# A change to a kernel

A Trainium2 kernel in raw Bass. Each change is traced through the code before it is run; then its result is given, and at the end why.

## The inputs

The reference program's inputs, by name, type and shape:

~~~text
x: float32 [8, 256, 1024]
ctx_4096: float32 [8, 256, 1024]
L0_attn_Wq: float32 [1024, 1024]
L0_attn_Wk: float32 [256, 1024]
L0_attn_Wv: float32 [256, 1024]
L0_attn_Wo: float32 [1024, 1024]
L0_ffn_weight: float32 [1024, 1024]
L0_ffn_bias: float32 [1024]
L0_ffn_centroids: float32 [64, 1024]
L0_ffn_assignments: int32 [1024]
~~~

## The kernel

This version passes the check below. Parts that the changes do not touch are left out, as marked.

~~~python
from contextlib import ExitStack
import concourse.bass as bass
from concourse import mybir
ALU = mybir.AluOpType
ACT = mybir.ActivationFunctionType
AX = mybir.AxisListType
F32 = mybir.dt.float32
I32 = mybir.dt.int32
BF16 = mybir.dt.bfloat16
P = 128
B, S, D = 8, 256, 1024
H, HKV, HD = 32, 8, 32
REP = H // HKV
KT_ = D // P
NT = S // P
NG = HKV // 4
WG = 6 * P
QG = S // 32
KEEP = 128
LO = KEEP // 32
NC = 64
SCALE = float(HD) ** -0.5
# ... lines 23 to 28 left out
COUNTS = 4
# ... lines 30 to 32 left out
for _g in range(LO, QG):
    HOFF.append(HOFF[-1] + 4 * width(_g))
def attention_jobs():
    jobs = []
    for G in range(NG):
        for qg in range(LO):
            jobs += [("pT", G, qg, 0), ("o", G, qg)]
        jobs.append(("flag", G))
        for qg in range(LO, QG):
# ... lines 42 to 79 stand in the diff
        def sb(name, shape, dt=F32):
            return st.enter_context(nc.sbuf_tensor(name, shape, dt))
        def sem(name):
            return st.enter_context(nc.semaphore(name))
        wqkv_sb = sb("wqkv_sb", [P, KT_, D + 2 * HKV * HD])
        wo_sb = sb("wo_sb", [P, KT_, D])
        wf_sb = sb("wf_sb", [P, KT_, D])
        cent_sb = sb("cent_sb", [P, KT_, NC])
        cos_sin = sb("cos_sin", [P, 2, S])
        mask_sb = sb("mask_sb", [P, 3 * P + 32])
        ident, rotate, spread = (mask_sb[:, j * P:(j + 1) * P] for j in range(3))
# ... lines 91 to 96 left out
        bias_sb = sb("bias_sb", [P, KT_])
# ... lines 98 to 102 left out
        xT = sb("xT", [P, KT_, S])
        oT = sb("oT", [P, KT_, S])
        qT = sb("qT", [P, NG, QG, REP * 32])
        kT = sb("kT", [P, NG, S])
        v_sb = sb("v_sb", [P, NT, HKV * HD])
        q_raw = sb("q_raw", [P, 2, 2 * S])
        q_sin = sb("q_sin", [P, 2 * S])
# ... lines 110 to 135 left out
        x1 = sb("x1", [P, NT, D])
        nT = sb("nT", [P, KT_, P])
# ... lines 138 to 142 left out
        picked = sb("picked", [P, NT])
        gate = sb("gate", [P, 2, NC])
# ... lines 145 to 150 left out
        quad = st.enter_context(nc.psum_tensor("quad", [P, 4, 512], F32))
        acc1 = [st.enter_context(nc.psum_tensor(f"acc1_{j}", [P, 512], F32)) for j in range(2)]
        acc2 = [st.enter_context(nc.psum_tensor(f"acc2_{j}", [P, 512], F32)) for j in range(2)]
        tables_in, wqkv_in, wo_in, wf_in, consts_ready = map(sem, ("tables_in", "wqkv_in", "wo_in", "wf_in", "consts_ready"))
# ... lines 155 to 160 left out
        var2, rstd2, xn2, ln2_step = sem("var2"), sem("rstd2"), sem("xn2"), sem("ln2_step")
        q_cos_ready, qk_ready = sem("q_cos_ready"), sem("qk_ready")
        s_full, s_free, s_stats = sem("s_full"), sem("s_free"), sem("s_stats")
        var_s, sd_ready = sem("var_s"), sem("sd_ready")
        bmax_ready, e_ready, p_ready, fail_ready, exact_done = map(
            sem, ("bmax_ready", "e_ready", "p_ready", "fail_ready", "exact_done"))
# ... lines 167 to 169 left out
        passed = sem("passed")
        fin_sel, fin_pe, fin_step, rows_ready, fix_in, fix_step, fix_out, cluster_ready, assign_in = map(
# ... lines 172 to 180 stand in the diff
        base_last = base_loop + (B - 2) * N2
# ... lines 182 to 188 stand in the diff
                return
            eng.wait_ge(s, v)
        def settle(eng):
            eng.sem_inc(passed, 1)
        class Turn:
            def wait_free(self, eng):
                wait(eng, self.free, self.b, self.per, self.n)
            def wait_read(self, eng):
                wait(eng, self.free, self.b, self.per, self.n + 1)
            def wait_full(self, eng):
                wait(eng, self.full, self.b, self.per, self.n + 1)
        class Attn(Turn):
            def __init__(self, b, *job):
                j, self.n = at1[job]
                self.b, self.per = b, N1
                self.ps, self.full, self.free = acc1[j], full1[j], free1[j]
        class Dense(Turn):
            def __init__(self, kind, b, *job):
                at = seqs[kind].index(job)
                if kind == "loop":
                    at += base_loop
                    self.b, self.per, self.n = b - 1, N2 // 2, at // 2
                else:
                    at += base[kind]
                    self.b, self.per, self.n = 0, 0, at // 2
                j = at % 2
                self.ps, self.full, self.free = acc2[j], full2[j], free2[j]
        def upper_group(b, G, qg):
            return b, 8 * G + qg - LO
        def lower_group(b, G, k):
            return b, 8 * G + LO + k
        def s_tiles(qg):
            o = HOFF[qg - LO]
            return s_sb[:, o:o + 4 * width(qg)].rearrange("p (i w) -> p i w", i=4)
        def parts(qg):
# ... lines 224 to 250 stand in the diff
                wait(sp, xn1, b, NT, 0)
                sp.dma_start(x_sb[:, :, :], x[b].rearrange("(t p) d -> p t d", p=P)).then_inc(x_in, 16)
            def load_next(b):
                sp.dma_start(ctxT_sb, ctx_t[b].rearrange("(k p) s -> p k s", p=P)).then_inc(ctxT_in, 16)
                wait(sp, o_out, b, 16 * NT, 0)
                sp.dma_start(x1[:, :, :], x[b].rearrange("(t p) d -> p t d", p=P)).then_inc(xres_in, 16)
            def layers_of(kind, b, pb):
                Dense(kind, b, "sim", -1, NT - 1).wait_full(sp)
                sp.dma_start(ctxv_sb, ctx_kv[pb].rearrange("(t p) d -> p t d", p=P)).then_inc(ctxv_in, 16)
                for t in range(NT):
                    Dense(kind, b, "ctx", -1, t, 1).wait_read(sp)
                    sp.dma_start(x2_dram[pb, t * P:(t + 1) * P, :], x1[:, t, :]).then_inc(x2_out, 16)
                for t in range(NT):
                    Dense(kind, b, "dense", -1, t, 1).wait_read(sp)
                    sp.dma_start(out[pb, t * P:(t + 1) * P, :], x1[:, t, :]).then_inc(o_out, 16)
# ... lines 266 to 287 left out
            sp.wait_ge(x2_out, 16 * NT * B)
            sp.wait_ge(o_out, 16 * NT * B)
        @block.tensor
        def _(pe):
            def begin(turn):
                turn.wait_free(pe)
                return turn
            def product(dst, lhs, rhs, steps=KT_):
                for k in range(steps):
                    mm = pe.matmul(dst, lhs(k), rhs(k), start=(k == 0), stop=(k == steps - 1))
                return mm
            def tile_T(turn, h):
                begin(turn)
# ... lines 301 to 340 stand in the diff
                w = width(qg)
                for i in range(4):
                    r = slice(32 * i, 32 * i + 32)
                    pe.matmul(quad[:, i, 0:w], qT[r, G, qg, :], kT[r, G, 0:w], start=True, stop=False, skip_group_check=True)
                for i in range(4):
                    r = slice(32 * i, 32 * i + 32)
                    mm = pe.matmul(quad[:, i, w - 32:w], spread[r, :], future[r, :],
                                   start=False, stop=True, skip_group_check=True)
                mm.then_inc(s_full, 1)
            def upper_scores(b, G, qg):
                if qg == LO:
                    wait(pe, qk_ready, b, 6, 3 * G + 3)
                scores(upper_group(b, G, qg), G, qg)
            def weights_T(b, G, qg):
# ... lines 355 to 360 left out
                for kb, rows in parts(qg):
                    turn = begin(Attn(b, "pT", G, qg, kb))
                    settle(pe)
                    for i in range(4):
                        o = i * w + kb * P
                        mm = pe.transpose(turn.ps[0:rows, i * P:(i + 1) * P], e_sb[:, qg % 2, o:o + rows], ident)
                    mm.then_inc(turn.full, 1)
            def values(b, G, qg):
                turn = begin(Attn(b, "o", G, qg))
                Attn(b, "pT", G, qg, len(parts(qg)) - 1).wait_read(pe)
                settle(pe)
                for i in range(4):
                    kv = 4 * G + i
                    for kb, rows in parts(qg):
                        pe.matmul(turn.ps[32 * i:32 * i + 32, 0:P], v_sb[0:rows, kb, kv * HD:(kv + 1) * HD],
                                  pT_sb[0:rows, kb, i * P:(i + 1) * P], start=(kb == 0), stop=True, skip_group_check=True)
                wait(pe, p_ready, b, 16, 8 * G + qg + 1)
                for i in range(4):
# ... lines 379 to 400 stand in the diff
                product(turn.ps[:, 0:S], lambda k: nT[:, k, :], lambda k: ctxT_sb[:, k, :]).then_inc(turn.full, 1)
            def context(kind, b, db, c):
# ... lines 403 to 405 left out
                for h in range(2):
                    turn = begin(Dense(kind, b, "ctx", -1, c, h))
# ... lines 408 to 433 stand in the diff
                        weights_T(b, G, k)
                        values(b, G, k)
                    turn = begin(Attn(b, "flag", G))
                    wait(pe, fail_ready, b, NG, G + 1)
                    pe.matmul(turn.ps[0:1, 0:16], ones[:, 0:1], fail[:, :], start=True, stop=True).then_inc(turn.full, 1)
                    for qg in range(LO, QG):
                        pieces(table, kind, b, G, qg)
# ... lines 441 to 443 left out
                        elif kind != "last":
                            upper_scores(b + 1, 0, qg)
# ... lines 446 to 463 stand in the diff
            pe.wait_ge(fin_sel, 1)
            pe.matmul(quad[0:NC, 0, 0:1], hits[:, :], ones[:, 0:1], start=True, stop=True).then_inc(fin_pe, 1)
            pe.wait_ge(cluster_ready, 1)
            for h in range(2):
                mm = pe.matmul(quad[:, h + 1, :], e_sb[0:NC, 0, 0:P], one_hot[:, h * 512:(h + 1) * 512], start=True, stop=True)
            mm.then_inc(fin_pe, 1)
        @block.vector
        def _(dve):
# ... lines 472 to 475 left out
                def start(self, b, k=0):
                    self.b, self.k = b, k
# ... lines 478 to 495 left out
            def layer_norm(b, n, per, src, link, var_sem, rstd_sem, xn_sem, xn_free):
                link.start(b, 2 * n)
                for h in range(2):
                    ins = v.bn_stats(stats[:, 6 * h:6 * h + 6], src[:, h * 512:(h + 1) * 512])
                link(ins, apart=True)
                link(v.bn_aggr(mv[:, :], stats[:, :]))
                v.tensor_scalar(veps[:, :], mv[:, 1:2], EPS, None, ALU.add).then_inc(var_sem, 1)
# ... lines 503 to 505 left out
                v.tensor_scalar(xn[:, :], src, mv[:, 0:1], rstd[:, 0:1], ALU.subtract, ALU.mult).then_inc(xn_sem, 1)
            def ln1(b, t, xn_free):
                if t == 0:
                    wait(dve, x_in, b, 16, 16)
# ... lines 510 to 531 stand in the diff
                for qg in range(LO, QG):
                    pb, n = upper_group(b, G, qg)
                    wait(dve, s_free, pb, 16, n + 1)
                    ins = v.tensor_reduce(nmax[:, qg, :], s_tiles(qg), AX.X, ALU.max, negate=True)
                c1(ins)
                v.tensor_scalar(bmax[:, LO:, :], nmax[:, LO:, :], SCALE, None, ALU.mult).then_inc(bmax_ready, 1)
                wait(dve, s_stats, b, 32 * NG, 32 * G + 32)
# ... lines 539 to 544 left out
            def first_threshold(b, G):
                wait(dve, sd_ready, b, NG, G + 1)
# ... lines 547 to 597 left out
            def select(b, G):
                last = (COUNTS - 1) % 2
                v.tensor_copy(cand[:, :, 0:1], tq[:, last, :].rearrange("p (n o) -> p n o", o=1))
                c1(v.tensor_scalar(tmp[:, 0, :], dq[:, last, :], -1.0, (WIN - 1) / 2, ALU.mult, ALU.add))
                c1(v.tensor_tensor(pick[:, :, :], iota8[:, :, :],
                                   tmp[:, 0, :].rearrange("p (n o) -> p n o", o=1).to_broadcast([P, 16, WIN]), ALU.is_equal))
                for m in range(2):
                    c1(v.tensor_tensor(prod[:, :, :], pick[:, :, :], cand[:, :, m:m + WIN], ALU.mult))
                    c1(v.tensor_reduce(thr[:, m, :], prod[:, :, :], AX.X, ALU.add))
                v.tensor_tensor(fail[:, :], thr[:, 0, :], thr[:, 1, :], ALU.is_equal).then_inc(fail_ready, 1)
# ... lines 608 to 633 left out
            def lower_max(b, G, k):
                pb, n = lower_group(b, G, k)
                wait(dve, s_full, pb, 16, n + 1)
                c1(v.tensor_reduce(nmax[:, k, :], quad[:, :, 0:width(k)], AX.X, ALU.max, negate=True))
                v.tensor_scalar(bmax[:, k, :], nmax[:, k, :], SCALE, None, ALU.mult).then_inc(bmax_ready, 1)
            def lower_inverse(b, G, k):
                pb, n = lower_group(b, G, k)
                wait(dve, s_free, pb, 16, n + 1)
                v.reciprocal(rinv[:, k % 2, :], rsum[:, k % 2, :]).then_inc(p_ready, 1)
            def masked(b, G, qg):
                w = width(qg)
                wait(dve, e_ready, b, 8, 4 * G + qg - LO + 1)
                for i in range(4):
                    n = 4 * (qg - LO) + i
                    e = e_sb[:, qg % 2, i * w:(i + 1) * w]
                    ins = v.scalar_tensor_tensor(e, tile(n), thr[:, 0, n:n + 1], e, ALU.is_ge, ALU.mult,
                                                 accum_out=rsum[:, qg % 2, i:i + 1])
                c1(ins)
                v.reciprocal(rinv[:, qg % 2, :], rsum[:, qg % 2, :]).then_inc(p_ready, 1)
            def head_out(b, G, qg):
                turn = Attn(b, "o", G, qg)
                turn.wait_full(dve)
                c1(v.tensor_copy(o_scale[:, :], turn.ps[:, P:2 * P]))
# ... lines 657 to 678 stand in the diff
            def context(kind, b, db, c):
                for h in range(2):
                    turn = Dense(kind, b, "ctx", -1, c, h)
                    turn.wait_full(dve)
                    xs = x1[:, c, h * 512:(h + 1) * 512]
                    v.tensor_tensor(xs, turn.ps[:, :], xs, ALU.add).then_inc(turn.free, 1)
                turn.wait_read(dve)
            def gate_pick(kind, b, db, t):
                turn = Dense(kind, b, "cent", -1, t)
# ... lines 688 to 756 stand in the diff
            v.tensor_scalar(one_hot, assign_sb, cluster_id[0:NC, :], None, ALU.is_equal).then_inc(fin_sel, 1)
# ... lines 758 to 760 left out
            v.tensor_scalar(e_sb[0:NC, 0, 0:P], ones[0:NC, :], small[0:NC, 0:1], None, ALU.mult).then_inc(cluster_ready, 1)
            dve.wait_ge(fin_pe, 2)
            v.tensor_copy(row_on, quad[:, 1:3, :])
            v.tensor_scalar(row_off, quad[:, 1:3, :], -1.0, 1.0, ALU.mult, ALU.add).then_inc(fin_step, 1)
            dve.wait_ge(fin_step, 2)
            v.tensor_reduce(flag_f[:, 0:1], row_off[0:1, :, :], AX.XY, ALU.add).then_inc(fin_step, 1)
# ... lines 767 to 769 left out
        def _(act):
            s = nc.scalar
# ... lines 772 to 793 stand in the diff
                wait(act, s_full, pb, 16, n + 1)
                s.activation(s_tiles(qg), quad[:, :, 0:width(qg)], ACT.Copy).then_inc(s_free, 1)
            def upper_stats(b, G, qg):
                pb, n = upper_group(b, G, qg)
                wait(act, s_free, pb, 16, n + 1)
                for n in range(4 * (qg - LO), 4 * (qg - LO) + 4):
                    m = 32 * qg
                    src = s_tiles(qg)[:, n % 4, 0:m]
                    for a, func in enumerate((ACT.Copy, ACT.Square)):
                        step_n = 32 * G + 2 * n + a
                        wait(act, s_stats, b, 32 * NG, step_n - 1)
                        s.activation(act_junk[:, step_n % 2, 0:m], src, func,
# ... lines 806 to 812 stand in the diff
                elif qg == LO:
                    wait(act, exact_done, b, NG, G + 1)
                for i in range(4):
                    src = quad[:, i, 0:w] if lower else s_tiles(qg)[:, i, :]
                    dst = e_sb[:, qg % 2, i * w:(i + 1) * w]
                    if lower:
                        ins = s.activation(dst, src, ACT.Exp, bias=bmax[:, qg, i:i + 1], scale=SCALE,
                                           accum_out=rsum[:, qg % 2, i:i + 1])
                    else:
                        ins = s.activation(dst, src, ACT.Exp, bias=bmax[:, qg, i:i + 1], scale=SCALE)
                ins.then_inc(s_free if lower else e_ready, 1)
# ... lines 824 to 868 stand in the diff
                upper_stats(0, 0, qg)
            body("first", 0)
            with act.Fori(1, B - 1) as b:
                body("loop", b)
# ... lines 873 to 932 stand in the diff
            body("last", B - 1)
            body("tail", B)
            pool.wait_ge(x2_out, 32 * B)
            pool.wait_ge(o_out, 16 * NT * B)
            pool.wait_ge(rows_ready, 1)
            rows_off = pool.value_load(flag_i[0:1, 0:1])
            with pool.If(rows_off > 0):
                with pool.Fori(0, B * NT) as n:
# ... lines 941 to 944 left out
                    g.tensor_tensor(fix_b, fix_b, wo_sb[:, 1, :], ALU.mult).then_inc(fix_step, 1)
# ... lines 946 to 962 left out
    wo = np.ascontiguousarray(np.asarray(inputs["L0_attn_Wo"]).T[order])
    wf = np.ascontiguousarray(np.asarray(inputs["L0_ffn_weight"]).T)
    cent = np.ascontiguousarray(np.asarray(inputs["L0_ffn_centroids"]).T)
# ... lines 966 to 987 left out
        qg = LO + n // 4
# ... lines 989 to 999 left out
    args = [nc.dram_tensor(f"in_{k}", a.shape, mybir.dt.from_np(a.dtype), kind="ExternalInput").ap() for k, a in arrays.items()]
# ... lines 1001 to 1005 left out
~~~

## The check

Each version is built for the chip and then run in the instruction-level simulator with its race detector on. The run must end, and the outputs must be finite and agree with the reference within bounds. A version can fail by a data race, a semaphore race, a deadlock, NaN or inf, wrong values, a read of memory that it has not written, or a refusal by the build. The simulator fills memory that was never written with NaN and refuses most reads of bytes that still belong to an earlier tile.

## Change 1, to the kernel above

~~~diff
--- before.py
+++ after.py
@@ -42,38 +42,33 @@
             jobs += [("pT", G, qg, 0), ("pT", G, qg, 1), ("o", G, qg)]
     assert len(jobs) % 2 == 0
     return jobs
-def projection_jobs(G, db):
-    return [("q", db, G, 0), ("q", db, G, 1), ("rot", db, G, 0), ("kv", db, G), ("rot", db, G, 1), ("rot", db, G, 2)]
-def normed_jobs(db):
-    return [("xT", db, t, h) for t in range(NT) for h in range(2)]
-def body_jobs(before, after):
-    q1, q0 = projection_jobs(1, 0), projection_jobs(0, 1)
+STEPS = {
+    (0, 0): [("wo", -1, 0, 0), ("wo", -1, 0, 1), ("wo", -1, 1, 0)],
+    (0, 1): [("wo", -1, 1, 1), ("ln2", -1, 0), ("q", 0, 1, 0)],
+    (0, 2): [("nT", -1, 0), ("q", 0, 1, 1), ("rot", 0, 1, 0), ("sim", -1, 0), ("ln2", -1, 1)],
+    (0, 3): [("kv", 0, 1), ("nT", -1, 1), ("sim", -1, 1), ("rot", 0, 1, 1), ("rot", 0, 1, 2)],
+    (0, 4): [("ctx", -1, 0)],
+    (0, 5): [("ctx", -1, 1), ("ln1", 1, 0)],
+    (0, 6): [("xT", 1, 0), ("ln1", 1, 1)],
+    (0, 7): [("xT", 1, 1), ("ln2", -1, 2)],
+    (1, 0): [("q", 1, 0, 0), ("mT", -1, 0), ("q", 1, 0, 1), ("rot", 1, 0, 0), ("cent", -1, 0)],
+    (1, 1): [("kv", 1, 0), ("rot", 1, 0, 1), ("rot", 1, 0, 2)],
+    (1, 2): [("dense", -1, 0, 0), ("ln2", -1, 3)],
+    (1, 3): [("dense", -1, 0, 1)],
+    (1, 4): [("mT", -1, 1), ("cent", -1, 1), ("dense", -1, 1, 0)],
+    (1, 5): [("dense", -1, 1, 1)],
+}
+PROLOGUE = [("xT", 0, 0), ("xT", 0, 1), ("q", 0, 0, 0), ("q", 0, 0, 1), ("rot", 0, 0, 0), ("kv", 0, 0), ("rot", 0, 0, 1), ("rot", 0, 0, 2)]
+def steps_of(kind, G, k):
+    batches = {"first": (0, 1), "loop": (-1, 0, 1), "last": (-1, 0), "tail": (-1,)}[kind]
+    return [piece for piece in STEPS.get((G, k), []) if piece[1] in batches]
+def dense_jobs(pieces):
     jobs = []
-    if before:
-        jobs += [("wo", -1, t, h) for t in range(NT) for h in range(2)]
-    jobs += q1[0:1]
-    jobs += q1[1:3]
-    if before:
-        jobs += [("nT", -1, 0, 0), ("nT", -1, 0, 1), ("sim", -1, 0)]
-    jobs += q1[3:]
-    if before:
-        jobs += [("nT", -1, 1, 0), ("nT", -1, 1, 1), ("sim", -1, 1)]
-        jobs += [("ctx", -1, c, h) for c in range(NT) for h in range(2)]
-    if after:
-        jobs += normed_jobs(1)
-    if after:
-        jobs += q0[0:1]
-    if before:
-        jobs += [("mT", -1, 0, 0), ("mT", -1, 0, 1), ("cent", -1, 0)]
-    if after:
-        jobs += q0[1:3]
-    if before:
-        jobs += [("dense", -1, 0, 0), ("dense", -1, 0, 1)]
-    if after:
-        jobs += q0[3:]
-    if before:
-        jobs += [("mT", -1, 1, 0), ("mT", -1, 1, 1), ("cent", -1, 1)]
-        jobs += [("dense", -1, 1, 0), ("dense", -1, 1, 1)]
+    for piece in pieces:
+        if piece[0] in ("xT", "nT", "mT", "ctx"):
+            jobs += [piece + (h,) for h in range(2)]
+        elif piece[0] not in ("ln1", "ln2"):
+            jobs.append(piece)
     return jobs
 def build(nc, x, ctx_kv, ctx_t, wqkv, wo, wf, cent, bias, assign, tables, masks, probe, out, x2_dram):
     with ExitStack() as st:
@@ -172,9 +167,9 @@
             sem, ("fin_sel", "fin_pe", "fin_step", "rows_ready", "fix_in", "fix_step", "fix_out", "cluster_ready", "assign_in"))
         at1 = {j: (n % 2, n // 2) for n, j in enumerate(attention_jobs())}
         N1 = len(attention_jobs()) // 2
-        pro = normed_jobs(0) + projection_jobs(0, 0)
-        seqs = {"first": body_jobs(False, True), "loop": body_jobs(True, True), "last": body_jobs(True, False)}
-        tail = [j for j in body_jobs(True, False) if j[1] == -1]
+        pro = dense_jobs(PROLOGUE)
+        seqs = {kind: [j for G in range(NG) for k in range(QG) for j in dense_jobs(steps_of(kind, G, k))]
+                for kind in ("first", "loop", "last", "tail")}
         base_first = len(pro)
         base_loop = base_first + len(seqs["first"])
         N2 = len(seqs["loop"])
@@ -182,7 +177,7 @@
         base_tail = base_last + len(seqs["last"])
         assert base_loop % 2 == 0 and N2 % 2 == 0
         base = {"pro": 0, "first": base_first, "last": base_last, "tail": base_tail}
-        seqs["pro"], seqs["tail"] = pro, tail
+        seqs["pro"] = pro
         def wait(eng, s, b, per, k):
             v = b * per + k
             if isinstance(v, int) and v <= 0:
@@ -224,27 +219,10 @@
             w = width(qg)
             return [(0, min(w, P))] + ([(1, w - P)] if w > P else [])
         block = st.enter_context(nc.Block())
-        STEPS = {
-            (0, 0): [("proj", "now", 1, 0)],
-            (0, 1): [("proj", "now", 1, 1), ("sim", "prev", 0)],
-            (0, 2): [("proj", "now", 1, 2)],
-            (0, 3): [("sim", "prev", 1)],
-            (0, 4): [("context", "prev", 0)],
-            (0, 5): [("context", "prev", 1)],
-            (0, 6): [("normed", "next", 0)],
-            (0, 7): [("normed", "next", 1)],
-            (1, 0): [("proj", "next", 0, 0), ("gate", "prev", 0)],
-            (1, 1): [("proj", "next", 0, 1), ("dense", "prev", 0)],
-            (1, 2): [("proj", "next", 0, 2), ("gate", "prev", 1)],
-            (1, 3): [("dense", "prev", 1)],
-        }
         def pieces(table, kind, b, G, k):
-            for name, when, *args in STEPS.get((G, k), []):
-                if when == "prev" and kind == "first" or when == "next" and kind in ("last", "tail") \
-                        or when == "now" and kind == "tail":
-                    continue
+            for name, db, *args in steps_of(kind, G, k):
                 if name in table:
-                    table[name](kind, b, {"prev": -1, "now": 0, "next": 1}[when], *args)
+                    table[name](kind, b, db, *args)
         @block.sync
         def _(sp):
             def load_x(b):
@@ -301,40 +279,32 @@
                 for j in range(4):
                     mm = pe.transpose(turn.ps[:, j * P:(j + 1) * P], xn[:, (4 * h + j) * P:(4 * h + j + 1) * P], ident)
                 mm.then_inc(turn.full, 1)
-            def normed(kind, b, db, t):
+            def x_T(kind, b, db, t):
                 wait(pe, xn1, b + db, NT, t + 1)
                 for h in range(2):
                     tile_T(Dense(kind, b, "xT", db, t, h), h)
-            def proj(kind, b, db, G, part):
-                w0 = G * WG
-                def q_pair(n):
-                    turn = begin(Dense(kind, b, "q", db, G, n))
-                    for a in range(2):
-                        c = w0 + (2 * n + a) * P
-                        mm = product(turn.ps[:, a * S:(a + 1) * S], lambda k: wqkv_sb[:, k, c:c + P], lambda k: xT[:, k, :])
-                    mm.then_inc(turn.full, 1)
-                def rot(n):
-                    src = Dense(kind, b, "q", db, G, n) if n < 2 else Dense(kind, b, "kv", db, G)
-                    src.wait_read(pe)
-                    cols = 2 * S if n < 2 else S
-                    turn = begin(Dense(kind, b, "rot", db, G, n))
-                    pe.matmul(turn.ps[:, 0:cols], rotate, q_raw[:, n % 2, 0:cols], start=True, stop=True).then_inc(turn.full, 1)
-                if part == 0:
-                    if G == 0:
-                        Dense(kind, b, "xT", db, NT - 1, 1).wait_read(pe)
-                    q_pair(0)
-                elif part == 1:
-                    q_pair(1)
-                    rot(0)
-                else:
-                    turn = begin(Dense(kind, b, "kv", db, G))
-                    product(turn.ps[:, 0:S], lambda k: wqkv_sb[:, k, w0 + 4 * P:w0 + 5 * P], lambda k: xT[:, k, :])
-                    for t in range(NT):
-                        mm = product(turn.ps[:, S + t * P:S + (t + 1) * P], lambda k: xT[:, k, t * P:(t + 1) * P],
-                                     lambda k: wqkv_sb[:, k, w0 + 5 * P:w0 + 6 * P])
-                    mm.then_inc(turn.full, 1)
-                    rot(1)
-                    rot(2)
+            def q_pair(kind, b, db, G, n):
+                if (G, n) == (0, 0):
+                    Dense(kind, b, "xT", db, NT - 1, 1).wait_read(pe)
+                turn = begin(Dense(kind, b, "q", db, G, n))
+                for a in range(2):
+                    c = G * WG + (2 * n + a) * P
+                    mm = product(turn.ps[:, a * S:(a + 1) * S], lambda k: wqkv_sb[:, k, c:c + P], lambda k: xT[:, k, :])
+                mm.then_inc(turn.full, 1)
+            def keys_values(kind, b, db, G):
+                c = G * WG + 4 * P
+                turn = begin(Dense(kind, b, "kv", db, G))
+                product(turn.ps[:, 0:S], lambda k: wqkv_sb[:, k, c:c + P], lambda k: xT[:, k, :])
+                for t in range(NT):
+                    mm = product(turn.ps[:, S + t * P:S + (t + 1) * P], lambda k: xT[:, k, t * P:(t + 1) * P],
+                                 lambda k: wqkv_sb[:, k, c + P:c + 2 * P])
+                mm.then_inc(turn.full, 1)
+            def rot(kind, b, db, G, n):
+                src = Dense(kind, b, "q", db, G, n) if n < 2 else Dense(kind, b, "kv", db, G)
+                src.wait_read(pe)
+                cols = 2 * S if n < 2 else S
+                turn = begin(Dense(kind, b, "rot", db, G, n))
+                pe.matmul(turn.ps[:, 0:cols], rotate, q_raw[:, n % 2, 0:cols], start=True, stop=True).then_inc(turn.full, 1)
             def scores(group, G, qg):
                 b, n = group
                 wait(pe, s_free, b, 16, n)
@@ -379,22 +349,24 @@
                     mm = pe.matmul(turn.ps[32 * i:32 * i + 32, P:2 * P], rinv[:, qg % 2, i:i + 1].to_broadcast([P, 32]),
                                    ident, start=False, stop=True, skip_group_check=True)
                 mm.then_inc(turn.full, 1)
-            def out_proj(kind, b):
-                Attn(b - 1, "o", NG - 1, QG - 1).wait_read(pe)
-                if kind == "loop":
+            def out_proj(kind, b, db, t, h):
+                if h == 0:
+                    Attn(b - 1, "o", NG - 1, LO - 1 if t == 0 else QG - 1).wait_read(pe)
+                if kind == "loop" and (t, h) == (0, 0):
                     pe.wait_ge(wo_in, 16)
-                for t in range(NT):
-                    for h in range(2):
-                        turn = begin(Dense(kind, b, "wo", -1, t, h))
-                        product(turn.ps[:, :], lambda k: oT[:, k, t * P:(t + 1) * P],
-                                lambda k: wo_sb[:, k, h * 512:(h + 1) * 512]).then_inc(turn.full, 1)
-            def norm_T(kind, b, name, t, n):
-                wait(pe, xn2, b - 1, 2 * NT, n + 1)
+                turn = begin(Dense(kind, b, "wo", -1, t, h))
+                product(turn.ps[:, :], lambda k: oT[:, k, t * P:(t + 1) * P],
+                        lambda k: wo_sb[:, k, h * 512:(h + 1) * 512]).then_inc(turn.full, 1)
+            def n_T(kind, b, db, t):
+                wait(pe, xn2, b - 1, 2 * NT, t + 1)
                 for h in range(2):
-                    tile_T(Dense(kind, b, name, -1, t, h), h)
-                Dense(kind, b, name, -1, t, 1).wait_read(pe)
+                    tile_T(Dense(kind, b, "nT", -1, t, h), h)
+            def m_T(kind, b, db, t):
+                wait(pe, xn2, b - 1, 2 * NT, NT + t + 1)
+                for h in range(2):
+                    tile_T(Dense(kind, b, "mT", -1, t, h), h)
             def sim(kind, b, db, t):
-                norm_T(kind, b, "nT", t, t)
+                Dense(kind, b, "nT", -1, t, 1).wait_read(pe)
                 if t == 0:
                     wait(pe, ctxT_in, b - 1, 16, 16)
                 turn = begin(Dense(kind, b, "sim", -1, t))
@@ -408,26 +380,24 @@
                     product(turn.ps[:, :], lambda k: p2[:, k, c * P:(c + 1) * P],
                             lambda k: ctxv_sb[:, k, h * 512:(h + 1) * 512], NT).then_inc(turn.full, 1)
             def gate_logits(kind, b, db, t):
-                if kind == "loop":
+                if kind == "loop" and t == 0:
                     pe.wait_ge(wf_in, 32)
-                norm_T(kind, b, "mT", t, NT + t)
+                Dense(kind, b, "mT", -1, t, 1).wait_read(pe)
                 turn = begin(Dense(kind, b, "cent", -1, t))
                 product(turn.ps[:, 0:NC], lambda k: nT[:, k, :], lambda k: cent_sb[:, k, :]).then_inc(turn.full, 1)
-            def dense(kind, b, db, t):
-                for h in range(2):
-                    turn = begin(Dense(kind, b, "dense", -1, t, h))
-                    for j in range(4):
-                        pe.matmul(turn.ps[:, j * P:(j + 1) * P], bias_sb[:, 4 * h + j:4 * h + j + 1].to_broadcast([P, P]),
-                                  ident, start=(j == 0), stop=False, skip_group_check=True)
-                    for k in range(KT_):
-                        mm = pe.matmul(turn.ps[:, :], nT[:, k, :], wf_sb[:, k, h * 512:(h + 1) * 512],
-                                       start=False, stop=(k == KT_ - 1), skip_group_check=True)
-                    mm.then_inc(turn.full, 1)
-            table = dict(proj=proj, sim=sim, context=context, normed=normed, gate=gate_logits, dense=dense)
+            def dense(kind, b, db, t, h):
+                turn = begin(Dense(kind, b, "dense", -1, t, h))
+                for j in range(4):
+                    pe.matmul(turn.ps[:, j * P:(j + 1) * P], bias_sb[:, 4 * h + j:4 * h + j + 1].to_broadcast([P, P]),
+                              ident, start=(j == 0), stop=False, skip_group_check=True)
+                for k in range(KT_):
+                    mm = pe.matmul(turn.ps[:, :], nT[:, k, :], wf_sb[:, k, h * 512:(h + 1) * 512],
+                                   start=False, stop=(k == KT_ - 1), skip_group_check=True)
+                mm.then_inc(turn.full, 1)
+            table = dict(xT=x_T, q=q_pair, kv=keys_values, rot=rot, wo=out_proj, nT=n_T, mT=m_T, sim=sim,
+                         ctx=context, cent=gate_logits, dense=dense)
             def body(kind, b):
                 for G in range(NG):
-                    if G == 0 and kind != "first":
-                        out_proj(kind, b)
                     for k in range(LO):
                         scores(lower_group(b, G, k), G, k)
                         pieces(table, kind, b, G, k)
@@ -446,18 +416,16 @@
                         values(b, G, qg)
             pe.wait_ge(tables_in, 64)
             pe.wait_ge(consts_ready, 1)
-            for t in range(NT):
-                normed("pro", 0, 0, t)
-            pe.wait_ge(wqkv_in, 32)
-            for part in range(3):
-                proj("pro", 0, 0, 0, part)
+            for name, *args in PROLOGUE:
+                if args == [0, 0, 0] and name == "q":
+                    pe.wait_ge(wqkv_in, 32)
+                table[name]("pro", 0, *args)
             for qg in range(LO, QG):
                 upper_scores(0, 0, qg)
             body("first", 0)
             with pe.Fori(1, B - 1) as b:
                 body("loop", b)
             body("last", B - 1)
-            out_proj("tail", B)
             for G in range(NG):
                 for k in range(QG):
                     pieces(table, "tail", B, G, k)
@@ -510,22 +478,28 @@
                 layer_norm(b, t, NT, x_sb[:, t, :], n1, var1, rstd1, xn1, xn_free)
             def ln2(b, n, xn_free):
                 layer_norm(b, n, 2 * NT, x1[:, n % NT, :], n2, var2, rstd2, xn2, xn_free)
-            def normed(kind, b, db, t):
+            def later_norm(kind, b, db, n):
+                free = None
+                if n % 2:
+                    free = Dense(kind, b, "nT" if n < 2 else "mT", -1, 0, 1)
+                elif n == 2:
+                    free = Dense(kind, b, "xT", 1, NT - 1, 1) if kind == "loop" else Dense(kind, b, "nT", -1, 1, 1)
+                ln2(b - 1, n, free)
+            def first_norm(kind, b, db, t):
                 if t:
                     free = Dense(kind, b, "xT", db, 0, 1)
                 else:
                     free = Dense(kind, b, "nT", -1, 1, 1) if kind == "loop" else None
                 ln1(b + db, t, free)
-            def proj(kind, b, db, G, part):
-                for n in ((), (0,), (1, 2))[part]:
-                    turn = Dense(kind, b, "rot", db, G, n)
-                    turn.wait_full(dve)
-                    wait(dve, qk_ready, b + db, 6, 3 * G + n)
-                    if n < 2:
-                        v.tensor_tensor(q_sin[:, :].rearrange("p (a s) -> p a s", a=2), turn.ps[:, :].rearrange("p (a s) -> p a s", a=2),
-                                        cos_sin[:, 1:2, :].to_broadcast([P, 2, S]), ALU.mult).then_inc(turn.free, 1)
-                    else:
-                        v.tensor_tensor(q_sin[:, 0:S], turn.ps[:, 0:S], cos_sin[:, 1, :], ALU.mult).then_inc(turn.free, 1)
+            def rotary(kind, b, db, G, n):
+                turn = Dense(kind, b, "rot", db, G, n)
+                turn.wait_full(dve)
+                wait(dve, qk_ready, b + db, 6, 3 * G + n)
+                if n < 2:
+                    v.tensor_tensor(q_sin[:, :].rearrange("p (a s) -> p a s", a=2), turn.ps[:, :].rearrange("p (a s) -> p a s", a=2),
+                                    cos_sin[:, 1:2, :].to_broadcast([P, 2, S]), ALU.mult).then_inc(turn.free, 1)
+                else:
+                    v.tensor_tensor(q_sin[:, 0:S], turn.ps[:, 0:S], cos_sin[:, 1, :], ALU.mult).then_inc(turn.free, 1)
             def tile(n):
                 return s_tiles(LO + n // 4)[:, n % 4, :]
             def upper_setup(b, G):
@@ -657,22 +631,20 @@
                 v.tensor_tensor(oT[:, 4 * G:4 * G + 4, 32 * qg:32 * qg + 32],
                                 turn.ps[:, 0:P].rearrange("p (r q) -> p r q", r=REP),
                                 o_scale[:, :].rearrange("p (r q) -> p r q", r=REP), ALU.mult).then_inc(turn.free, 1)
-            def residual(kind, b, t):
-                if t == 0:
+            def residual(kind, b, db, t, h):
+                if (t, h) == (0, 0):
                     wait(dve, xres_in, b - 1, 16, 16)
-                for h in range(2):
-                    turn = Dense(kind, b, "wo", -1, t, h)
-                    turn.wait_full(dve)
-                    xs = x1[:, t, h * 512:(h + 1) * 512]
-                    v.tensor_tensor(xs, turn.ps[:, :], xs, ALU.add).then_inc(turn.free, 1)
-                turn.wait_read(dve)
+                turn = Dense(kind, b, "wo", -1, t, h)
+                turn.wait_full(dve)
+                xs = x1[:, t, h * 512:(h + 1) * 512]
+                v.tensor_tensor(xs, turn.ps[:, :], xs, ALU.add).then_inc(turn.free, 1)
+                if h:
+                    turn.wait_read(dve)
             def sim(kind, b, db, t):
                 turn = Dense(kind, b, "sim", -1, t)
                 turn.wait_full(dve)
                 c2(v.tensor_reduce(small[:, 0:1], turn.ps[:, 0:S], AX.X, ALU.max, negate=True))
                 v.tensor_scalar(small[:, 1:2], small[:, 0:1], XSCALE, None, ALU.mult).then_inc(smax_ready, 1)
-                if t == 0:
-                    ln2(b - 1, 1, Dense(kind, b, "nT", -1, 0, 1))
                 turn.wait_read(dve)
                 c2(v.reciprocal(small[:, 3:4], small[:, 2:3]))
                 v.tensor_scalar(p2[:, t, :], p2[:, t, :], small[:, 3:4], None, ALU.mult).then_inc(p2_ready, 1)
@@ -688,69 +660,67 @@
                 turn.wait_full(dve)
                 c2(v.tensor_reduce(small[:, 0:1], turn.ps[:, 0:NC], AX.X, ALU.max, negate=True))
                 v.tensor_scalar(small[:, 1:2], small[:, 0:1], 10.0, None, ALU.mult).then_inc(gmax_ready, 1)
-                if t == 0:
-                    ln2(b - 1, 3, Dense(kind, b, "mT", -1, 0, 1))
                 turn.wait_read(dve)
                 c2(v.reciprocal(small[:, 3:4], small[:, 2:3]))
                 c2(v.tensor_scalar(gate[:, 1, :], gate[:, 0, :], small[:, 3:4], 0.01, ALU.mult, ALU.is_gt))
                 v.tensor_tensor(hits[:, :], hits[:, :], gate[:, 1, :], ALU.max)
                 c2(v.tensor_reduce(picked[:, t:t + 1], gate[:, 1, :], AX.X, ALU.max))
-            def dense_out(kind, b, db, t):
+            def dense_out(kind, b, db, t, h):
                 wait(dve, x2_out, b - 1, 16 * NT, 16 * NT)
-                for h in range(2):
-                    turn = Dense(kind, b, "dense", -1, t, h)
-                    turn.wait_full(dve)
-                    xs = x1[:, t, h * 512:(h + 1) * 512]
-                    v.scalar_tensor_tensor(xs, turn.ps[:, :], picked[:, t:t + 1], xs, ALU.mult, ALU.add).then_inc(turn.free, 1)
-            table = dict(proj=proj, sim=sim, context=context, normed=normed, gate=gate_pick, dense=dense_out)
-            def start2(kind, b):
-                c2.start(b - 1)
-                residual(kind, b, 0)
-                residual(kind, b, 1)
-                ln2(b - 1, 0, None)
+                turn = Dense(kind, b, "dense", -1, t, h)
+                turn.wait_full(dve)
+                xs = x1[:, t, h * 512:(h + 1) * 512]
+                v.scalar_tensor_tensor(xs, turn.ps[:, :], picked[:, t:t + 1], xs, ALU.mult, ALU.add).then_inc(turn.free, 1)
+            def residual_after(kind, b, db, t, h):
+                if (t, h) != (0, 0):
+                    residual(kind, b, db, t, h)
+            table = dict(rot=rotary, ln1=first_norm, ln2=later_norm, wo=residual_after, sim=sim, ctx=context,
+                         cent=gate_pick, dense=dense_out)
             def body(kind, b):
                 c1.start(b)
+                if kind != "first":
+                    c2.start(b - 1)
                 for G in range(NG):
+                    lower_max(b, G, 0)
                     upper_setup(b, G)
-                    if G == 1 and kind != "first":
-                        free = Dense(kind, b, "xT", 1, NT - 1, 1) if kind != "last" else Dense(kind, b, "nT", -1, 1, 1)
-                        ln2(b - 1, 2, free)
+                    if G == 0 and kind != "first":
+                        residual(kind, b, -1, 0, 0)
                     first_threshold(b, G)
-                    for k in range(4):
+                    for k in range(LO):
+                        if k:
+                            lower_max(b, G, k)
                         count(k)
+                        lower_inverse(b, G, k)
                         if k < COUNTS - 1:
                             update(k)
+                        else:
+                            select(b, G)
                         if k:
                             head_out(b, G, k - 1)
-                        if G == 0 and k == 0 and kind != "first":
-                            start2(kind, b)
-                        lower_max(b, G, k)
                         pieces(table, kind, b, G, k)
-                        lower_inverse(b, G, k)
-                    select(b, G)
                     head_out(b, G, LO - 1)
                     exact(b, G)
                     dve.sem_inc(exact_done, 1)
                     for qg in range(LO, QG):
-                        pieces(table, kind, b, G, qg)
                         masked(b, G, qg)
                         if qg > LO:
                             head_out(b, G, qg - 1)
+                        pieces(table, kind, b, G, qg)
                     head_out(b, G, QG - 1)
                 assert c1.k == CHAIN1, c1.k
                 assert kind == "first" or c2.k == CHAIN2, c2.k
             for t in range(NT):
                 ln1(0, t, Dense("pro", 0, "xT", 0, 0, 1) if t else None)
-            for part in range(3):
-                proj("pro", 0, 0, 0, part)
+            for name, *args in PROLOGUE:
+                if name == "rot":
+                    rotary("pro", 0, *args)
             body("first", 0)
             with dve.Fori(1, B - 1) as b:
                 body("loop", b)
             body("last", B - 1)
-            start2("tail", B)
+            c2.start(B - 1)
+            residual("tail", B, -1, 0, 0)
             for G in range(NG):
-                if G == 1:
-                    ln2(B - 1, 2, Dense("tail", B, "nT", -1, 1, 1))
                 for k in range(QG):
                     pieces(table, "tail", B, G, k)
             dve.wait_ge(assign_in, 16)
@@ -772,22 +742,24 @@
             def copy_out(turn, dst, rows=P, cols=512):
                 turn.wait_full(act)
                 s.activation(dst, turn.ps[0:rows, 0:cols], ACT.Copy).then_inc(turn.free, 1)
-            def normed(kind, b, db, t):
+            def x_T(kind, b, db, t):
                 for h in range(2):
                     turn = Dense(kind, b, "xT", db, t, h)
                     turn.wait_full(act)
                     s.activation(xT[:, 4 * h:4 * h + 4, t * P:(t + 1) * P],
                                  turn.ps[:, :].rearrange("p (k n) -> p k n", k=4), ACT.Copy).then_inc(turn.free, 1)
-            def proj(kind, b, db, G, part):
-                turn = Dense(kind, b, *[("q", db, G, 0), ("q", db, G, 1), ("kv", db, G)][part])
+            def raw_q(kind, b, db, G, n):
+                turn = Dense(kind, b, "q", db, G, n)
                 turn.wait_full(act)
-                wait(act, qk_ready, b + db, 6, 3 * G + part - 1)
-                if part < 2:
-                    s.activation(q_raw[:, part, :], turn.ps[:, :], ACT.Copy).then_inc(turn.free, 1)
-                else:
-                    s.activation(q_raw[:, 0, 0:S], turn.ps[:, 0:S], ACT.Copy)
-                    s.activation(v_sb[:, :, 4 * G * HD:4 * (G + 1) * HD], turn.ps[:, S:2 * S].rearrange("p (t c) -> p t c", t=NT),
-                                 ACT.Copy).then_inc(turn.free, 1)
+                wait(act, qk_ready, b + db, 6, 3 * G + n - 1)
+                s.activation(q_raw[:, n, :], turn.ps[:, :], ACT.Copy).then_inc(turn.free, 1)
+            def raw_kv(kind, b, db, G):
+                turn = Dense(kind, b, "kv", db, G)
+                turn.wait_full(act)
+                wait(act, qk_ready, b + db, 6, 3 * G + 1)
+                s.activation(q_raw[:, 0, 0:S], turn.ps[:, 0:S], ACT.Copy)
+                s.activation(v_sb[:, :, 4 * G * HD:4 * (G + 1) * HD], turn.ps[:, S:2 * S].rearrange("p (t c) -> p t c", t=NT),
+                             ACT.Copy).then_inc(turn.free, 1)
             def upper_store(b, G, qg):
                 wait(act, p_ready, b, 16, 8 * (G - 1) + qg + 1)
                 pb, n = upper_group(b, G, qg)
@@ -806,7 +778,7 @@
                                      accum_out=ssum[:, a, n:n + 1]).then_inc(s_stats, 1)
             def exps(b, G, qg):
                 w = width(qg)
-                wait(act, bmax_ready, b, 10, 5 * G + (1 if qg >= LO else qg + 2))
+                wait(act, bmax_ready, b, 10, 5 * G + (2 if qg >= LO else 1 if qg == 0 else qg + 2))
                 lower = qg < LO
                 if lower:
                     pass
@@ -824,45 +796,50 @@
             def p_out(b, G, qg):
                 for kb, rows in parts(qg):
                     copy_out(Attn(b, "pT", G, qg, kb), pT_sb[0:rows, kb, :], rows=rows)
-            def norm_T(kind, b, name, t):
+            def n_T(kind, b, db, t, name="nT"):
                 for h in range(2):
                     copy_out(Dense(kind, b, name, -1, t, h), nT[:, 4 * h:4 * h + 4, :].rearrange("p k n -> p (k n)"))
+            def m_T(kind, b, db, t):
+                n_T(kind, b, db, t, "mT")
             def sim(kind, b, db, t):
-                norm_T(kind, b, "nT", t)
                 wait(act, smax_ready, b - 1, NT, t + 1)
                 turn = Dense(kind, b, "sim", -1, t)
                 s.activation(p2[:, t, :], turn.ps[:, 0:S], ACT.Exp, bias=small[:, 1:2], scale=XSCALE,
                              accum_out=small[:, 2:3]).then_inc(turn.free, 1)
             def gate_exp(kind, b, db, t):
-                norm_T(kind, b, "mT", t)
                 wait(act, gmax_ready, b - 1, NT, t + 1)
                 turn = Dense(kind, b, "cent", -1, t)
                 s.activation(gate[:, 0, :], turn.ps[:, 0:NC], ACT.Exp, bias=small[:, 1:2], scale=10.0,
                              accum_out=small[:, 2:3]).then_inc(turn.free, 1)
-            table = dict(proj=proj, sim=sim, normed=normed, gate=gate_exp)
+            copies = dict(xT=x_T, q=raw_q, kv=raw_kv, nT=n_T, mT=m_T)
+            softmaxes = dict(sim=sim, cent=gate_exp)
             def body(kind, b):
                 for G in range(NG):
                     ahead = (b, 1) if G == 0 else (b + 1, 0) if kind != "last" else None
                     for k in range(LO):
                         exps(b, G, k)
-                        pieces(table, kind, b, G, k)
+                        pieces(copies, kind, b, G, k)
                         p_out(b, G, k)
-                    exps(b, G, LO)
+                        pieces(softmaxes, kind, b, G, k)
                     for qg in range(LO, QG):
+                        if qg == LO:
+                            pieces(copies, kind, b, G, qg)
+                            exps(b, G, qg)
                         if qg + 1 < QG:
                             exps(b, G, qg + 1)
-                        pieces(table, kind, b, G, qg)
+                        if qg > LO:
+                            pieces(copies, kind, b, G, qg)
                         p_out(b, G, qg)
+                        pieces(softmaxes, kind, b, G, qg)
                         if ahead:
                             upper_store(*ahead, qg)
                             if qg > LO:
                                 upper_stats(*ahead, qg - 1)
                     if ahead:
                         upper_stats(*ahead, QG - 1)
-            for t in range(NT):
-                normed("pro", 0, 0, t)
-            for part in range(3):
-                proj("pro", 0, 0, 0, part)
+            for name, *args in PROLOGUE:
+                if name in copies:
+                    copies[name]("pro", 0, *args)
             for qg in range(LO, QG):
                 upper_store(0, 0, qg)
             for qg in range(LO, QG):
@@ -873,60 +850,55 @@
             body("last", B - 1)
             for G in range(NG):
                 for k in range(QG):
-                    pieces(table, "tail", B, G, k)
+                    pieces(copies, "tail", B, G, k)
+                    pieces(softmaxes, "tail", B, G, k)
         @block.gpsimd
         def _(pool):
             g = nc.gpsimd
             def power(b, n, per, got, made):
                 wait(pool, got, b, per, n + 1)
                 g.tensor_tensor(rstd[:, :], veps[:, :], half[:, 16:17], ALU.pow).then_inc(made, 1)
-            def normed(kind, b, db, t):
+            def first_norm(kind, b, db, t):
                 power(b + db, t, NT, var1, rstd1)
-            def proj(kind, b, db, G, part):
-                for n in ((), (0,), (1, 2))[part]:
-                    turn = Dense(kind, b, "rot", db, G, n)
-                    turn.wait_full(pool)
-                    done = 3 * G + n + 1
-                    raw = q_raw[:, n % 2, :]
-                    if n < 2:
-                        g.tensor_tensor(raw.rearrange("p (a s) -> p a s", a=2), raw.rearrange("p (a s) -> p a s", a=2),
-                                        cos_sin[:, 0:1, :].to_broadcast([P, 2, S]), ALU.mult).then_inc(q_cos_ready, 1)
-                    else:
-                        g.tensor_tensor(raw[:, 0:S], raw[:, 0:S], cos_sin[:, 0, :], ALU.mult).then_inc(q_cos_ready, 1)
-                    wait(pool, q_cos_ready, b + db, 6, done)
-                    turn.wait_read(pool)
-                    if n < 2:
-                        for a in range(2):
-                            dst = qT[:, G, :, (2 * n + a) * 32:(2 * n + a + 1) * 32]
-                            ins = g.tensor_tensor(dst, raw[:, a * S:(a + 1) * S].rearrange("p (g q) -> p g q", q=32),
-                                                  q_sin[:, a * S:(a + 1) * S].rearrange("p (g q) -> p g q", q=32), ALU.add)
-                    else:
-                        ins = g.tensor_tensor(kT[:, G, :], raw[:, 0:S], q_sin[:, 0:S], ALU.add)
-                    ins.then_inc(qk_ready, 1)
+            def later_norm(kind, b, db, n):
+                power(b - 1, n, 2 * NT, var2, rstd2)
+            def rotary(kind, b, db, G, n):
+                turn = Dense(kind, b, "rot", db, G, n)
+                turn.wait_full(pool)
+                done = 3 * G + n + 1
+                raw = q_raw[:, n % 2, :]
+                if n < 2:
+                    g.tensor_tensor(raw.rearrange("p (a s) -> p a s", a=2), raw.rearrange("p (a s) -> p a s", a=2),
+                                    cos_sin[:, 0:1, :].to_broadcast([P, 2, S]), ALU.mult).then_inc(q_cos_ready, 1)
+                else:
+                    g.tensor_tensor(raw[:, 0:S], raw[:, 0:S], cos_sin[:, 0, :], ALU.mult).then_inc(q_cos_ready, 1)
+                wait(pool, q_cos_ready, b + db, 6, done)
+                turn.wait_read(pool)
+                if n < 2:
+                    for a in range(2):
+                        dst = qT[:, G, :, (2 * n + a) * 32:(2 * n + a + 1) * 32]
+                        ins = g.tensor_tensor(dst, raw[:, a * S:(a + 1) * S].rearrange("p (g q) -> p g q", q=32),
+                                              q_sin[:, a * S:(a + 1) * S].rearrange("p (g q) -> p g q", q=32), ALU.add)
+                else:
+                    ins = g.tensor_tensor(kT[:, G, :], raw[:, 0:S], q_sin[:, 0:S], ALU.add)
+                ins.then_inc(qk_ready, 1)
             def spread_of(b, G):
                 wait(pool, var_s, b, NG, G + 1)
                 g.tensor_tensor(sd[:, :], tmp[:, 1, :], half[:, 0:16], ALU.pow).then_inc(sd_ready, 1)
-            def sim(kind, b, db, t):
-                if t == 0:
-                    power(b - 1, 1, 2 * NT, var2, rstd2)
-            def gate_power(kind, b, db, t):
-                if t == 0:
-                    power(b - 1, 3, 2 * NT, var2, rstd2)
-            table = dict(proj=proj, normed=normed, sim=sim, gate=gate_power)
+            table = dict(rot=rotary, ln1=first_norm, ln2=later_norm)
             def body(kind, b):
                 for G in range(NG):
                     if kind != "tail":
                         spread_of(b, G)
-                    if kind != "first":
-                        power(b - 1, 2 * G, 2 * NT, var2, rstd2)
                     for k in range(QG):
                         pieces(table, kind, b, G, k)
             pool.wait_ge(tables_in, 64)
             pool.wait_ge(consts_ready, 1)
             for t in range(NT):
-                normed("pro", 0, 0, t)
-            for part in range(3):
-                proj("pro", 0, 0, 0, part)
+                first_norm("pro", 0, 0, t)
+            for name, *args in PROLOGUE:
+                if name == "rot":
+                    rotary("pro", 0, *args)
             body("first", 0)
             with pool.Fori(1, B - 1) as b:
                 body("loop", b)
~~~

### Trace

1. The hunks, in order.
 - Jobs: `projection_jobs`, `normed_jobs` and `body_jobs` give way to one `STEPS` table, `PROLOGUE`, `steps_of` and `dense_jobs`. These fix the order of the `acc2` turns.
 - `seqs` is now derived from that table, and `pieces` reads it.
 - PE: `normed`, `proj`, `out_proj` and `norm_T` split into `x_T`, `q_pair`, `keys_values`, `rot`, `out_proj(t, h)`, `n_T` and `m_T`.
 - DVE: ln2 and the residual become pieces. `lower_max` moves ahead of `upper_setup` and `count`, and `select` moves inside k=3.
 - ACT: `bmax_ready` values change, and pieces split into `copies` (before `p_out`) and `softmaxes` (after it).
 - Pool: the powers become `ln2` pieces.

2. Is the new `bmax_ready` numbering right? Per G, DVE now increments for lower 0, upper, lower 1, 2, 3, giving 5G+1 to 5G+5. ACT waits for 1 when qg is 0, 2 for upper, and qg+2 otherwise (3, 4, 5). These match one to one.

3. `exps(b, G, 0)` may now run before `upper_setup`. It writes `rsum[:, 0]` and `e_sb[:, 0]`. The last reader of `rsum[:, 0]` is the reciprocal in `masked(6)`, which DVE issues before `lower_max(b, G, 0)`, whose chained successor raises `bmax_ready`. `e_sb[:, 0]` was last transposed for qg=6, and ACT's own `p_out(6)` waited for that full. The overlap is ordered.

4. `wo` turn (0,0) now waits only for `Attn(b - 1, "o", NG - 1, LO - 1)`. With t=0 it reads `oT` columns 0..127, which are qg 0..3, and G=1 qg=3 is the last writer of those. Turn (1,0) waits for qg=7. Does this batch overwrite columns 0..31 too early? `head_out(b, 0, 0)` runs at k=1 on DVE. By then `residual` has waited for the fulls of (0,0), (0,1) and (1,0), so the t=0 reads have ended. Turn (1,1) reads columns 128..255, and those are next written by `head_out(b, 0, 4)`, after its own full was awaited in step (0,1).

5. `xn` reuse. The DVE order is ln2 0, ln2 1, ln1 0, ln1 1, ln2 2, ln2 3. The `free` turns are none, nT 0, nT 1, xT 0, xT 1 (nT 1 in "last" and "tail") and mT 0. For ln2 0 the earlier reader is mT 1. `gate_pick` of t=1 waited for cent 1, which PE issues after mT 1. This one holds.

6. `q_raw[:, 0]` for G=1 waits for `3 * G + n - 1` = 2, though kv's rotation completes at 3. What covers the gap? PE's `upper_scores` at qg=LO waits for `3 * G + 3`, and ACT passed the matching `s_full` in `upper_store` before the next q turn. That closes it.

7. Now the `acc2` slots of the loop body, numbered from `dense_jobs` in STEPS order: wo00=0, wo01=1, wo10=2; wo11=3, q10=4; nT00=5, nT01=6, q11=7, rot10=8, sim0=9; kv=10, nT10=11, nT11=12, sim1=13, rot11=14, rot12=15. `base_loop` is asserted even, so the slot is the parity of that number. `begin` runs `wait(eng, self.free, self.b, self.per, self.n)`, which means the turn two positions earlier must have been freed.

8. Step (0,2) by hand. rot10 (8) needs nT01 (6), freed by ACT's `n_T` copy, which comes before `p_out(2)`. sim0 (9) needs q11 (7), another ACT copy. PE therefore leaves the pieces and reaches `weights_T(b, 0, 2)`. ACT gets pT in `p_out(2)`, then runs the sim0 softmax and frees 9. DVE is waiting in `turn.wait_read` of sim0 and proceeds to `later_norm` 1. By then DVE has already done `lower_inverse(2)` and `head_out(1)`. Step (0,2) runs through.

9. Step (0,3) by hand.
 - PE issues `scores(3)`, then the pieces `("kv", 0, 1), ("nT", -1, 1), ("sim", -1, 1), ("rot", 0, 1, 1), ("rot", 0, 1, 2)`.
 - kv (10) needs rot10 (8), freed by DVE in step (0,2). nT10 (11) needs sim0 (9), freed. nT11 (12) needs kv (10), an ACT copy.
 - sim1 (13) needs nT10 (11), an ACT copy, and also nT11 read, which ACT copies too. rot11 (14) needs nT11 (12). All are available.
 - rot12 (15) needs sim1 (13) freed.

10. Who frees sim1? Only ACT's `sim`: `s.activation(p2[:, t, :], ...).then_inc(turn.free, 1)`. It now sits in `softmaxes`, and ACT's body is `exps`, `pieces(copies, ...)`, `p_out(b, G, k)`, `pieces(softmaxes, ...)`. So at k=3 ACT must first finish `p_out(b, 0, 3)`, whose `copy_out` does `turn.wait_full(act)` on `Attn(b, "pT", 0, 3, 0)`.

11. Who fills that pT turn? PE does, in `weights_T(b, G, k)`. The PE body is `scores`, `pieces(table, kind, b, G, k)`, then `weights_T`, then `values`. The pT transposes for k=3 therefore lie behind rot12's `begin` in PE's stream. PE waits for sim1's free; ACT, ahead of sim1's exponent, waits for pT full from PE. Nothing else increments either semaphore. The Trainium skill says each engine has its own instruction stream and that ScalarE's queue is strict FIFO. TensorE's reordering only pulls LDWEIGHTS ahead and cannot pass the wait for the matmul. The cycle is closed.

12. Could an earlier count satisfy the wait? `self.n` is the number of all earlier turns in that slot, and each turn frees once, so the count stays one short. DVE cannot help: in its sim piece it has posted `smax_ready` and sits in `turn.wait_read(dve)` of sim1. "first" has no -1 pieces, so it passes (0,3). The first "loop" trip, b=1, stops.

13. The remaining spots, briefly. In (1,0), cent is the last piece, and the next turn in its slot lies in a later step. In (1,4), dense(1,0) needs mT11, an ACT copy, and dense(1,1) needs cent 1, but in step (1,5), after `p_out(4)`. Neither closes a cycle. Hidden scratch aliases in lines 110 to 135 cannot be judged, and the stop does not depend on them.

14. Weighing: the numbering, `oT`, `xn` and `q_raw` changes close. The wait cycle PE rot12 → ACT sim1 softmax → ACT `p_out(3)` → PE `weights_T(3)` occurs on every schedule in trip b=1, before any output of batch 0 is complete. The forecast is a deadlock.

Verdict before the run: it deadlocks (chance of passing: 4 in 100).

### Result

The version deadlocked.

~~~text
DeadlockException: Deadlock detected!
simulate(): machine quiescent with 14 timeline(s) still parked — deadlock:
  Core 0: ACT waits for PE, PE waits for ACT.
  The program has branches, so an instruction said to be still to come may never run.
  Core 0: ACT is stuck at I-9409 (Activation, kernel.py:744): full1_0 (Sem109) is 24 and must be >= 25. PE I-1046 (Matmult, kernel.py:336) adds 1 on each pass of its loop, and PE is stuck in that loop at I-1281; 41 more instructions would add to it.
  Core 0: PE is stuck at I-1281 (Matmult, kernel.py:307): free2_1 (Sem116) is 19 and must be >= 20. ACT I-9365 (Activation, kernel.py:744) adds 1 on each pass of its loop, and ACT is stuck in that loop at I-9409; 46 more instructions would add to it.
  Core 0: SP is stuck at I-96 (DMACopy, kernel.py:240): free2_1 (Sem116) is 19
~~~

## Trying a fix

Steps 10 and 11 found this cycle: ACT at I-9409 lacks `full1_0` 25, and PE at I-1281 lacks `free2_1` 20, which sim1's exponent supplies. The repair must move sim1's slot successor behind `weights_T(3)`; placing `sim` last in (0, 3) does so.

~~~diff
--- before.py
+++ after.py
@@ -47,5 +47,5 @@
     (0, 1): [("wo", -1, 1, 1), ("ln2", -1, 0), ("q", 0, 1, 0)],
     (0, 2): [("nT", -1, 0), ("q", 0, 1, 1), ("rot", 0, 1, 0), ("sim", -1, 0), ("ln2", -1, 1)],
-    (0, 3): [("kv", 0, 1), ("nT", -1, 1), ("sim", -1, 1), ("rot", 0, 1, 1), ("rot", 0, 1, 2)],
+    (0, 3): [("kv", 0, 1), ("nT", -1, 1), ("rot", 0, 1, 1), ("rot", 0, 1, 2), ("sim", -1, 1)],
     (0, 4): [("ctx", -1, 0)],
     (0, 5): [("ctx", -1, 1), ("ln1", 1, 0)],
~~~

The loop order becomes nT11=12, rot11=13, rot12=14, sim1=15. The rotations need only ACT's nT copies, sim1 needs rot11 freed by DVE, and its successor is ctx01=17 in step (0, 4). Job counts and their parities stay. Steps (1, 0), (1, 4) and the "last" and "tail" orders close no cycle by hand. The risk is a race in the reordered work of later steps or left-out lines, hidden until now by the stop. Chance of passing: 82 in 100.

The patched version passed the check.

The run confirms that the cycle is gone and that none appears later; the patched version was not run on a chip. The patch cures the fault. It gives up issuing sim1 ahead of both rotations. Placing `sim` between them looks possible too (not run). "The repair must move sim1's slot successor behind `weights_T(3)`" is too strong: running ACT's `sim` ahead of `p_out`, as before the change, also removes an edge of the cycle (not run). "The rotations need only ACT's nT copies" is false: `src.wait_read(pe)` also needs the q and kv copies. The hand check of `(1, 4)` leaned on left-out PE lines.

## Why change 1 failed

A turn may begin only when the turn two positions earlier is freed, so that free must be reachable without anything the waiting engine issues later. The rule comes from the code's waits. Before the change, ACT ran `sim` inside `pieces`, ahead of `p_out`, and both rotations stood ahead of sim1 in the job order; the change turned both around. The Trainium skill gives each engine its own stream and lets TensorE pull only LDWEIGHTS ahead, so a chip would hang too (not run).

The trace in hindsight. The forecast of a deadlock was right, and steps 10 and 11 decided it.

Step 5 is false for the first loop trip: "For ln2 0 the earlier reader is mT 1". "first" runs no -1 pieces, so the previous reader of `xn` there is `("xT", 1, 1)`; mT 1 is right only for later trips. That reader is covered as well, since the later q, kv and rot turns of "first" follow it on PE and DVE waited for the rot turns.

In step 11, "Nothing else increments either semaphore" is too strong: the slot's free semaphore also rises with DVE's `wo` and `rot` turns, and the message counts further instructions that would add to each semaphore. What holds is step 12: each turn frees once, and no instruction that can still be reached supplies the missing count.

Step 13 on `(1, 4)` and `(1, 5)` leans on PE lines left out after `pieces(table, kind, b, G, qg)`, and its scratch aliases could not be judged from the printed lines. The first result settled only the stop in `(0, 3)`. The patched version ran through the later steps and passed, so the check found no deadlock or race there.

To carry over. When work on a two-slot ring is reordered, or one engine's frees move behind another wait, check for each turn that the engine freeing the turn two positions earlier can reach that free without anything the waiting engine issues later.
